# A change to a kernel

A Trainium2 kernel in raw Bass. Each change is traced through the code before it is run; then its result is given, and at the end why.

## The inputs

The reference program's inputs, by name, type and shape:

~~~text
L0_attn_X: float32 [4, 512, 512]
L0_attn_ln_w: float32 [512]
L0_attn_ln_b: float32 [512]
L0_attn_W_in: float32 [512, 1536]
L0_attn_W_out: float32 [512, 512]
L0_ffn_gate_w: float32 [512, 64]
L0_ffn_bias: float32 [64]
L0_ffn_w_gate: float32 [64, 512, 192]
L0_ffn_w_up: float32 [64, 512, 192]
L0_ffn_w_down: float32 [64, 192, 512]
L0_ffn_ws_gate: float32 [512, 192]
L0_ffn_ws_up: float32 [512, 192]
L0_ffn_ws_down: float32 [192, 512]
~~~

## The kernel

This version passes the check below. Parts that the changes do not touch are left out, as marked.

~~~python
from contextlib import ExitStack
import concourse.bass as bass
import numpy as np
from concourse import mybir
F32 = mybir.dt.float32
F32R = mybir.dt.float32r
U32 = mybir.dt.uint32
ALU = mybir.AluOpType
ACT = mybir.ActivationFunctionType
AX = mybir.AxisListType.X
D = 512
T = 2048
NT = 16
B = 4
S = 512
NH = 16
DH = 32
E = 64
# ... lines 19 to 24 left out
ROW = D + E
EPS = 1e-5
BIG = 3.0e38
# ... lines 28 to 33 stand in the diff
NP = 8
C_ID, C_TK, C_N = 0, 128, 272
def shape_constants():
# ... lines 37 to 42 left out
    ang = np.repeat((np.arange(S, dtype=np.float32)[:, None] * inv[None, :]).astype(np.float32), 2, axis=-1)
    r = np.zeros((DH, 2, S), np.float32)
# ... lines 45 to 55 left out
def macaron_kernel(nc, X_in, ln_w, ln_b, W_in, W_out, gate_w, bias, w_gate, w_up, w_down,
# ... lines 57 to 59 left out
    with ExitStack() as ctx:
        base = 16 * 1024 + 128
        names = {}
        def at(name, off, shape, dt=F32):
            names[name] = names.get(name, 0) + 1
            return nc.alloc_sbuf_tensor_at(f"{name}_{names[name]}", shape, dt, offset=base + off)
        def sem(name):
            return ctx.enter_context(nc.semaphore(name))
        X = at("X", 0, [128, NT, D])
# ... lines 69 to 73 left out
        ps = [ctx.enter_context(nc.psum_tensor(f"ps{i}", [128, 2, 512], F32)) for i in range(4)]
        def bank(i):
            return ps[i // 2][:, i % 2, :]
        s_x = [sem(f"s_x{g}") for g in range(4)]
        s_c, s_ln, s_fw, s_gw = sem("s_c"), sem("s_ln"), sem("s_fw"), sem("s_gw")
        s_wqk, s_wv, s_rp, s_wo = sem("s_wqk"), sem("s_wv"), sem("s_rp"), sem("s_wo")
        ya_d, yb_d, yc_d = [nc.dram_tensor(n, [T, D], F32, kind="Internal").ap() for n in ("ya_d", "yb_d", "yc_d")]
        AW = 156 * KB
        wqk = at("wqk", AW, [128, 2, 4, 2, 128], F32R)
        wv = [at("wv", AW + 16 * KB, [128, 4, D], F32R), at("wv", 131 * KB, [128, 4, D], F32R)]
        wout = at("wout", AW + 24 * KB, [128, 4, D])
        rp = at("rp", AW + 32 * KB, [128, 2, S])
        AT = 35 * KB
        St = [at("St", AT + 16 * KB * j, [98, 2, 4, S], F32R) for j in range(3)]
        xT = [at("xT", AT + 48 * KB + 8 * KB * j, [128, 4, S], F32R) for j in range(2)]
        V = [at("V", AT + 64 * KB + 8 * KB * j, [128, 4, D]) for j in range(2)]
# ... lines 90 to 95 stand in the diff
        t2 = at("t2", o + 4 * KB, [128, 2, S])
        ZH = [at("ZH", o + 8 * KB + 2 * KB * j, [128, D]) for j in range(2)]
# ... lines 98 to 105 left out
        OP, NM = [at("sm", o + 608 + 64 * j, [128, NT]) for j in range(2)]
        VEa, SQa, TMa = [at("sm", AW + 48 * KB + 128 * j, [128, 2, NT]) for j in range(3)]
# ... lines 108 to 114 stand in the diff
        s_m = [sem(f"s_m{j}") for j in range(3)]
        a_ones, a_add, a_fill = sem("a_ones"), sem("a_add"), sem("a_fill")
        a_bs, a_mv, a_ve, a_ln, a_sq, a_rs, a_stat = [sem("a_" + x) for x in ("bs", "mv", "ve", "ln", "sq", "rs", "stat")]
        a_zh, a_xz, a_tt, a_xF, a_xh, a_xT = [sem("a_" + x) for x in ("zh", "xz", "tt", "xF", "xh", "xT")]
        a_Vmm, a_V, a_P, a_shuf, a_rot, a_cos, a_qk = [sem("a_" + x) for x in ("Vmm", "V", "P", "shuf", "rot", "cos", "qk")]
# ... lines 120 to 127 stand in the diff
        s_dn = [sem(f"s_dn{r}") for r in range(NR)]
        s_xn = [sem(f"s_xn{r}") for r in range(8)]
        s_buf = [sem(f"s_buf{r}") for r in range(NB)]
        s_w, s_y = sem("s_w"), sem("s_y")
# ... lines 132 to 134 left out
        f_bs, f_mv, f_ve, f_ln, f_sq, f_rs, f_xn, f_tr, f_xT, f_lg = [sem("f_" + x) for x in (
            "bs", "mv", "ve", "ln", "sq", "rs", "xn", "tr", "xT", "lg")]
# ... lines 137 to 139 left out
        f_bT, f_bTs, f_gt, f_gu, f_sg, f_h, f_d, f_ev = [sem("f_" + x) for x in ("bT", "bTs", "gt", "gu", "sg", "h", "d", "ev")]
        class Ffn:
            def __init__(f, n, y, ring_at, gw_at, ws_at, A1, A2):
                f.n, f.y = n, y
                f.ring = [(at("gu", g * KB, [128, 4, 4, F]), at("wd", d * KB, [128, 3, D])) for g, d in ring_at]
                f.gw = at("gw", gw_at * KB, [128, 4, E])
                f.wsgu = at("wsgu", ws_at * KB, [128, 2, 4, F])
                f.wsd = at("wsd", (ws_at + 6) * KB, [128, 2, D])
                A1, A2 = A1 * KB, A2 * KB
                f.xnT = at("xnT", A1, [128, 4, T])
                f.XN = at("XN", A1 + 32 * KB, [128, 4, D])
# ... lines 151 to 191 left out
        f1 = Ffn(0, (ya_d, yb_d), [(g, g + 12) for g in (46, 64, 82, 100, 0, 166)] + [(18, 184), (190, 158)], 35, 36, 118, 158)
        f2 = Ffn(1, (o_rows, yc_d), [(36, 48), (107, 119), (125, 137), (143, 18), (0, 12), (165, 177), (183, 24), (54, 157)], 66, 56, 67, 157)
        def stored(e, f, i):
            n = len(f.xn)
            e.wait_ge(s_xn[i % n], 32 * f.n + 16 * (i // n + 1))
        def scattered(e, f, x):
            e.wait_ge(s_out[x % 2], 16 * (E // 2 * f.n + x // 2 + 1))
        has = {}
        turned = []
        def turn(e, who, empty, value):
            has[who] = (len(turned) + 1) % 2
            if len(turned) >= 2:
                e.wait_ge(*turned[-2])
            turned.append((empty, value))
            return bank(has[who])
        def pe_tile(e, f, i):
            e.wait_ge(f_xn, 16 * f.n + i + 1)
            if f.n == 0 and i == 0:
                e.wait_ge(s_c, 32)
            bk = turn(e, (f.n, "xT", i), f_xT, 16 * f.n + i + 1)
# ... lines 212 to 223 left out
        def pe_shared_up(e, f, gq, parts=(0, 1, 2)):
# ... lines 225 to 235 left out
            if 1 in parts:
                for c in range(4):
                    for w, o in ((gate, 0), (up, 64)):
                        t = e.matmul(bank(br)[o:o + 64, :], w[:, c, 128:F], x[:, c, :], start=(c == 0), stop=(c == 3),
                                     tile_position=(0, o), skip_group_check=True)
# ... lines 241 to 244 left out
        def pe_shared_down(e, f, gq, pairs=(0, 1)):
            h = f.hTs[gq % 2]
            for r in pairs:
# ... lines 248 to 257 left out
                e.matmul(bank(0), h[0:64, 1, a], f.wsd[0:64, 1, :], start=False, stop=True, tile_position=(0, 0),
                         skip_group_check=True).then_inc(f_dn, 1)
                e.matmul(bank(1), h[64:128, 1, b], f.wsd[64:128, 1, :], start=True, stop=False, tile_position=(64, 0),
                         skip_group_check=True)
                e.matmul(bank(1), h[:, 0, b], f.wsd[:, 0, :], start=False, stop=True, skip_group_check=True).then_inc(f_dn, 1)
# ... lines 263 to 269 left out
        def pe_first(e, f):
            e.wait_ge(f_fst, f.n + 1)
            e.transpose(bank(4)[0:CAP, 0:E], f.first[:, :], cst[0:E, C_ID:C_ID + E]).then_inc(f_fT, 1)
# ... lines 273 to 295 left out
        def pe_gate_up(e, f, q):
# ... lines 297 to 303 left out
            for m in range(2):
                bk = ps[1 + q % 2 * 2][:, m, :]
                for j in range(3):
                    for c in range(4):
                        for k in range(2):
                            t = e.matmul(bk[64 * k:64 * k + 64, CAP * j:CAP * j + CAP], gu[:, 2 * k + m, c, j:F:3],
                                         f.bufT[(2 * q + k) % 4][:, c, :], start=(c == 0), stop=(c == 3),
                                         tile_position=(0, 64 * k), skip_group_check=True)
                t.then_inc(f_gu, 1)
        def pe_down(e, f, q):
# ... lines 314 to 320 left out
            for j in range(3):
                for k in range(2):
                    p = slice(64 * k, 64 * k + 64)
                    t = e.matmul(bank(4 + k)[0:CAP, :], f.h[q % 2][p, CAP * j:CAP * j + CAP], wd[p, j, :], start=(j == 0),
                                 stop=(j == 2), tile_position=(64 * k, 0), skip_group_check=True)
                    if j == 2:
                        t.then_inc(f_d, 1)
# ... lines 328 to 337 left out
        def pe_atile(e, i):
            e.wait_ge(a_zh, i + 1)
            bk = turn(e, ("xF", i), a_xF, i + 1)
            for c in range(4):
                t = e.transpose(bk[:, 128 * c:128 * c + 128], ZH[i % 2][:, c:D:4], ident)
            t.then_inc(a_tt, 1)
        def pe_value(e, i, third):
            j = i % 4
# ... lines 346 to 352 stand in the diff
                c, (x, y) = n // 3, parts[n % 3]
                t = e.matmul(bk, xT[y][:, c, 128 * j:128 * j + 128], wv[x][:, c, :], start=(n == 0), stop=(n == 11))
            if third == 2:
                t.then_inc(a_Vmm, 1)
        def pe_project(e, u, k, third):
            b = u // 4
# ... lines 359 to 379 stand in the diff
            e.wait_ge(a_lse, u + 1)
            bk = turn(e, ("mh", u), a_mhl, u + 1)
            for qt in range(4):
                t = e.transpose(bk[0:4, 128 * qt:128 * qt + 128], Ls[:, qt, :], ident)
            t.then_inc(a_rows, 1)
        def pe_expo(e, u, j):
            d, hl, kt = St[u % 3], j % 4, j // 4
            n = 16 * u + j
            if j == 0:
                for h in range(4):
# ... lines 390 to 395 stand in the diff
                     start=True, stop=True).then_inc(a_ST, 1)
        def pe_weigh(e, u, kt):
# ... lines 398 to 401 left out
            for hl in range(4):
                n = 16 * u + 4 * kt + hl
                h = 4 * (u % 4) + hl
                e.wait_ge(a_exp, n + 1)
                t = e.matmul(bank(6)[32 * hl:32 * hl + 32, :], V[b % 2][:, kt, DH * h:DH * h + DH], PT[n % NP][:, :],
                             start=(kt == 0), stop=(kt == 3), tile_position=(0, 32 * hl), skip_group_check=True)
            t.then_inc(a_pv, 1)
        def pe_result(e, i, cs=range(4)):
            b, j = i // 4, i % 4
            if 0 in cs:
                if j == 0:
                    e.wait_ge(s_wo, 16)
                turn(e, ("x2", i), a_x2, i + 1)
            bk = bank(has["x2", i])
            for c in cs:
                if j == 0:
                    e.wait_ge(a_dr, 4 * b + c + 1)
                t = e.matmul(bk, cT[(4 * b + c) % 5][:, 128 * j:128 * j + 128], wout[:, c, :], start=(c == 0), stop=(c == 3))
            if 3 in cs:
                t.then_inc(a_O, 1)
# ... lines 422 to 435 stand in the diff
        def scores_at(j):
            return [s for s in range(16) if (j == 0 or s * 13 > 16 * (j - 1)) and s * 13 <= 16 * j]
        filled = []
        def pe_fill(e):
            filled.append(1)
            bk = turn(e, ("fill", len(filled)), a_fill, len(filled))
            e.matmul(bk[:, 0:C_N], ident, cst[:, :], start=True, stop=True).then_inc(a_fill, 1)
        def pe_busy(e, n):
            for _ in range(n):
                e.matmul(bank(2)[:, 0:C_N], ident, cst[:, :], start=True, stop=True)
        def pe_attention(e):
            pe_busy(e, 25)
# ... lines 448 to 454 stand in the diff
                    pe_logits(e, f2, 11)
                for j in range(16):
                    if u == NU - 1 and 2 <= j < 14:
                        pe_tile(e, f2, j - 2)
                    if u == NU - 1 and 6 <= j:
                        for i in {14: (8, 9), 15: (10,)}.get(j, (j - 6,)):
                            pe_logits(e, f2, i)
                    if nxt:
                        for s in scores_at(j):
                            pe_scores(e, u + 1, s)
                    if now and j >= 3:
                        pe_expo(e, u, j - 3)
                    if back and j < 3:
# ... lines 468 to 485 stand in the diff
                        e.wait_ge(a_exp, 16 * NU)
                        pe_shared_up(e, f2, 0, (0,))
                    if j in T_AT[:len(new)]:
                        pe_atile(e, new[T_AT.index(j)])
                    for h, at_ in ((0, FIRST), (1, SECOND)):
                        if j in at_:
                            third = at_.index(j)
                            if val is not None:
                                pe_value(e, val + h, third)
                            if result_of(u, h) is not None:
                                pe_result(e, result_of(u, h), ((0, 1), (2,), (3,))[third])
# ... lines 497 to 502 left out
                    if nxt and j == 15:
                        pe_rows(e, u + 1)
                    if u == NU and j in (8, 10, 12, 14):
                        pe_result(e, u - 4 + (j - 8) // 2)
        def pe_warm(e, n):
            for _ in range(n):
                e.matmul(bank(7), X[:, 0, 0:128], X[:, 0, :], start=True, stop=True)
# ... lines 510 to 547 left out
        def act_tile(e, f, i):
            e.wait_ge(f_tr, 16 * f.n + i + 1)
            if f.n and i == 0:
                e.wait_ge(a_ST, 16 * (NU - 1))
                e.wait_ge(a_Vmm, NT)
                e.wait_ge(a_P, 2 * NU)
            e.copy(f.xnT[:, :, 128 * i:128 * i + 128],
                   bank(has[f.n, "xT", i]).rearrange("p (c t) -> p c t", c=4)).then_inc(f_xT, 1)
# ... lines 556 to 560 left out
        def act_shared_down(e, f, gq, js=range(4)):
            for j in js:
                i = 4 * gq + j
                e.wait_ge(f_dn, 16 * f.n + i + 1)
                if i < 4:
                    stored(e, f, NT - len(f.xn) + i)
                else:
                    e.wait_ge(s_ys[i % 4], 64 * f.n + 16 * (i // 4))
                e.activation(f.XN[:, i % 4, :], bank(i % 2), ACT.Copy, scale=0.5).then_inc(f_shc, 1)
# ... lines 570 to 578 stand in the diff
            SC, W = f.R[0][:, :, :], f.R[5][:, :, :]
# ... lines 580 to 589 left out
            e.dma_start(f.xn_d[:, D:ROW].rearrange("(i p) e -> p i e", p=128), W).then_inc(s_w, 16)
# ... lines 591 to 593 left out
        def act_experts(e, f):
            for st in range(E // 2 + 1):
                if st < E // 2:
                    for x in (2 * st, 2 * st + 1):
                        e.wait_ge(f_bT, 64 * f.n + x + 1)
                        if st >= 2:
                            e.wait_ge(f_gu, 64 * f.n + 2 * (st - 2) + 2)
                        e.copy(f.bufT[x % 4][:, :, :], bank(x % 2)[:, 0:4 * CAP].rearrange("p (c t) -> p c t", c=4)).then_inc(f_bTs, 1)
                        if x >= 8:
                            e.wait_ge(f_ev, 64 * f.n + x - 7)
                        e.copy(f.gt[:, x % 8:x % 8 + 1], f.buf[x % NB][:, D + x:D + x + 1]).then_inc(f_gt, 1)
                q = st - 1
                if q >= 0:
                    e.wait_ge(f_gu, 64 * f.n + 2 * q + 1)
# ... lines 608 to 619 left out
        def act_atile(e, i):
# ... lines 621 to 623 left out
            if i >= 4:
                e.wait_ge(a_xT, i - 3)
            for c in range(4):
                t = e.activation(xF[i % 4][:, c, :], bank(has["xF", i])[:, 128 * c:128 * c + 128], ACT.Identity,
                                 bias=lnb[:, c:c + 1], scale=lnw[:, c:c + 1])
            t.then_inc(a_xF, 1)
        def act_split(e, u, k):
            e.wait_ge(a_qk, 2 * u + k + 1)
            if k == 0 and u:
                for h in range(4):
                    e.wait_ge(s_st[(u - 1) % 3][h], 48 * ((u - 1) // 3 + 1))
            e.copy(hi(k), lo(k)).then_inc(a_hi, 1)
        def act_scores(e, u, j):
            hl, qt = j // 4, j % 4
            n = 16 * u + j
            bk = bank((4, 5, 7)[n % 3])
            e.wait_ge(a_max, n + 1)
            e.activation(bk, bk, ACT.Exp, bias=Mx[:, qt, hl:hl + 1], accum_out=Dn[:, qt, hl:hl + 1]).then_inc(a_den, 1)
        def act_log(e, u):
            e.wait_ge(a_den, 16 * u + 16)
            if u:
                e.wait_ge(a_lse, u)
            e.activation(Ln[:, :, :], Dn[:, :, :], ACT.Ln).then_inc(a_log, 1)
        def act_expo(e, u, j):
            n = 16 * u + j
# ... lines 649 to 654 stand in the diff
            if u >= 3:
                e.wait_ge(a_ST, 16 * (u - 2))
            for j in range(2):
                e.dma_start(St[u % 3][96 + j:97 + j, 0, :, :].bitcast(F32), mh[:, j, :].bitcast(F32)).then_inc(s_m[u % 3], 16)
        def stack(e, u, hs=range(4)):
            e.wait_ge(a_lo, 2 * u + 2)
            if u >= 3:
                e.wait_ge(a_ST, 16 * (u - 2))
            for j in hs:
                for s_, x in enumerate((slice(1, 3), slice(1, 4, 2), slice(0, 3, 2))):
                    e.dma_start(St[u % 3][32 * s_:32 * s_ + 32, :, j, :].bitcast(F32),
                                HL[32 * j:32 * j + 32, x, :].bitcast(F32)).then_inc(s_st[u % 3][j], 16)
        def act_attention(e):
            e.preload_act_table(ACT.Sqrt)
            act_stats(e, 0)
# ... lines 670 to 676 stand in the diff
                    if u == NU - 2 and j == 9:
                        act_root(e, f2, 0)
                    if u == NU - 1 and 2 <= j < 14:
# ... lines 680 to 684 left out
                    if nxt:
                        for s in scores_at(j):
                            act_scores(e, u + 1, s)
                    if far and j in S_AT:
# ... lines 689 to 702 stand in the diff
            e.dma_start(lnw[:, :], ln_w.rearrange("(p c) -> p c", c=4)).then_inc(s_ln, 16)
            e.dma_start(lnb[:, :], ln_b.rearrange("(p c) -> p c", c=4)).then_inc(s_ln, 16)
# ... lines 705 to 720 stand in the diff
            for r in range(2):
# ... lines 722 to 760 left out
        def dve_tile(e, f, i):
            e.wait_ge(f_rs, f.rooted(i))
            n = len(f.xn)
            if i >= n:
                e.wait_ge(f_xT, 16 * f.n + i - n + 1)
                stored(e, f, i - n)
            e.tensor_scalar(f.xn[i % n].rearrange("p (c q) -> p c q", c=4), X[:, i, :].rearrange("p (q c) -> p c q", c=4),
                            f.MV[:, i, 0:1], f.RS[:, i:i + 1], ALU.subtract, ALU.mult).then_inc(f_xn, 1)
        def pairs(ap, r):
            return ap.rearrange("p (a b t) -> p a b t", a=2, b=2)[:, :, r, :]
        def dve_shared_mul(e, f, gq):
# ... lines 772 to 777 left out
            e.tensor_tensor(f.hTs[gq % 2][:, 0, :], f.sgs[:, 0, :], bank(bu), ALU.mult)
            for r in range(2):
                t = e.tensor_tensor(pairs(f.hTs[gq % 2][64 * r:64 * r + 64, 1, :], r), pairs(f.sgs[0:64, 1, :], r),
# ... lines 781 to 789 stand in the diff
            e.tensor_copy(wqk[:, 0, :, :, :], qkr[:, :, :, :]).then_inc(w_hi, 1)
        def dve_route(e, f):
# ... lines 792 to 799 left out
            def part(ap, o, m, j):
# ... lines 801 to 808 stand in the diff
            h1, l1 = part(P1, 0, 128, 4), part(P1, 512, 128, 4)
# ... lines 810 to 817 left out
            e.tensor_tensor(u2, l1[:, :, 0::2], l1[:, :, 1::2], ALU.max).then_inc(f_step, 1)
# ... lines 819 to 824 stand in the diff
            e.wait_ge(f_step, 15 * f.n + 5)
# ... lines 826 to 887 left out
            e.tensor_scalar(f.tokf[:, :], bank(4)[0:CAP, 0:E], float(T), float(T), ALU.is_gt, ALU.mult).then_inc(f_tokd, 1)
            e.wait_ge(f_tokd, 2 * f.n + 1)
            e.scalar_tensor_tensor(out=f.tok[:, :], in0=f.tokf[:, :], scalar=float(T), in1=bank(4)[0:CAP, 0:E],
                                   op0=ALU.add, op1=ALU.subtract).then_inc(f_tokd, 1)
        def dve_experts(e, f):
            for q in range(E // 2 + 1):
                if q < E // 2:
                    if q >= 2:
                        e.wait_ge(f_d, 64 * f.n + 2 * (q - 2) + 2)
# ... lines 897 to 902 stand in the diff
                        e.wait_ge(f_gt, 64 * f.n + x + 1)
                        if x >= NO:
                            scattered(e, f, x - NO)
                        elif x == 4:
                            for r in range(4):
                                e.wait_ge(s_ys[r], 64 * f.n + 64)
                        e.tensor_scalar(f.osb[x % NO][:, :], bank(4 + x % 2)[0:CAP, :], f.gt[:, x % 8:x % 8 + 1],
                                        None, ALU.mult).then_inc(f_ev, 1)
        def dve_stat(e, i):
            if i < 4:
                e.wait_ge(s_y0[i], 32)
                e.tensor_tensor(X[:, i, :], X[:, i, :], Y1[:, i, :], ALU.add).then_inc(a_add, 1)
            else:
                e.wait_ge(a_mv, i - 3)
            e.wait_ge(a_add, i + 1)
            e.bn_stats(BSa[:, i % 4, :], X[:, i, :]).then_inc(a_bs, 1)
            e.wait_ge(a_bs, i + 1)
            e.bn_aggr(MVa[:, i, :], BSa[:, i % 4, :]).then_inc(a_mv, 1)
        def dve_spreads(e, k):
            g = slice(4 * k, 4 * k + 4)
# ... lines 923 to 932 left out
        def dve_center(e, i):
# ... lines 934 to 936 left out
            e.tensor_scalar(ZH[i % 2][:, :], X[:, i, :], MVa[:, i, 0:1], RSa[:, 1, i:i + 1], ALU.subtract, ALU.mult).then_inc(a_zh, 1)
        def dve_halve(e, i):
            b, cols = i // 4, slice(128 * (i % 4), 128 * (i % 4) + 128)
            if b and i % 4 == 0:
                e.wait_ge(a_P, 8 * b)
                e.wait_ge(a_Vmm, 4 * b)
            e.wait_ge(a_xF, i + 1)
            e.tensor_copy(xT[0][:, :, cols], xF[i % 4][:, :, :]).then_inc(a_xh, 1)
            e.wait_ge(a_xh, i + 1)
            e.tensor_tensor(xT[1][:, :, cols], xF[i % 4][:, :, :], xT[0][:, :, cols].bitcast(F32), ALU.subtract).then_inc(a_xT, 1)
        def dve_value(e, i):
            b, j = i // 4, i % 4
            e.wait_ge(a_Vmm, i + 1)
            if b >= 2 and j == 0:
                e.wait_ge(a_pv, 4 * (4 * b - 5) + 4)
            e.tensor_copy(V[b % 2][:, j, :], bank(has["V", i])).then_inc(a_V, 1)
        def dve_project(e, u, k):
            bk = bank(has["P", u, k])
            e.wait_ge(a_P, 2 * u + k + 1)
            if u:
                e.wait_ge(a_qk, 2 * (u - 1) + k + 1)
            e.stream_shuffle(t2[:, k, :], bk, [i ^ 1 for i in range(32)]).then_inc(a_shuf, 1)
            if u == 0 and k == 0:
                e.wait_ge(s_rp, 16)
# ... lines 961 to 966 stand in the diff
            e.tensor_tensor(t2[:, k, :], t2[:, k, :], rp[:, 1, :], ALU.mult).then_inc(a_rot, 1)
            e.wait_ge(a_rot, 2 * u + k + 1)
            e.wait_ge(a_cos, 2 * u + k + 1)
            e.tensor_tensor(lo(k), lo(k), t2[:, k, :], ALU.add).then_inc(a_qk, 1)
        def rest(e, u, k):
            e.wait_ge(a_hi, 2 * u + k + 1)
            e.tensor_tensor(HL[:, 3 * k, :], lo(k), hi(k).bitcast(F32), ALU.subtract).then_inc(a_lo, 1)
        def dve_scores(e, u, j):
            hl, qt = j // 4, j % 4
            n = 16 * u + j
            e.wait_ge(a_sc, n + 1)
            if j == 0 and u:
                e.wait_ge(a_lse, u)
                e.wait_ge(a_den, 16 * u)
            e.tensor_reduce(Mx[:, qt, hl:hl + 1], bank((4, 5, 7)[n % 3]), AX, ALU.max, negate=True).then_inc(a_max, 1)
        def dve_lse(e, u):
            e.wait_ge(a_log, u + 1)
            if u:
                e.wait_ge(a_rows, u)
            e.tensor_tensor(Ls[:, :, :], Mx[:, :, :], Ln[:, :, :], ALU.subtract).then_inc(a_lse, 1)
        def dve_drain(e, u):
# ... lines 988 to 990 left out
            e.tensor_copy(cT[u % 5][:, :], bank(6)).then_inc(a_dr, 1)
        def dve_rows(e, u):
# ... lines 993 to 995 left out
            e.tensor_copy(mh[:, 0, :], bank(has["mh", u])[0:4, :]).then_inc(a_mhh, 1)
            e.wait_ge(a_mhh, u + 1)
            e.tensor_tensor(mh[:, 1, :], bank(has["mh", u])[0:4, :], mh[:, 0, :].bitcast(F32), ALU.subtract).then_inc(a_mhl, 1)
        def dve_result(e, i):
# ... lines 1000 to 1002 left out
            e.tensor_tensor(X[:, i, :], X[:, i, :], bank(has["x2", i]), ALU.add).then_inc(a_x2, 1)
        def dve_attention(e):
            for i in range(4):
                dve_stat(e, i)
# ... lines 1007 to 1010 left out
            dve_halve(e, 0)
# ... lines 1012 to 1018 stand in the diff
                    if u == NU - 2 and j == 8:
                        dve_spread(e, f2, 0)
                    if u == NU - 2 and j == 11:
                        dve_root(e, f2, 0, False)
                    if u == NU - 2 and j > 11:
# ... lines 1024 to 1029 stand in the diff
                        for s in scores_at(j):
                            dve_scores(e, u + 1, s)
                    if nxt and j == 15:
                        dve_lse(e, u + 1)
                    if back and j == 7:
# ... lines 1035 to 1058 stand in the diff
                    if val is not None and j in (10, 14):
                        dve_value(e, val + (10, 14).index(j))
                    if j in (10, 14) and result_of(u, (10, 14).index(j)) is not None:
                        dve_result(e, result_of(u, (10, 14).index(j)))
                    if j + 1 in T_AT[:len(new)]:
                        dve_center(e, new[T_AT.index(j + 1)])
                    if new_halves(u) is not None and j in H_AT:
                        dve_halve(e, new_halves(u) + H_AT.index(j))
                    if j == 11 and u + 3 < NU:
                        dve_weights(e, u + 3)
                    if u == NU and j in (8, 10, 12, 14):
                        dve_result(e, u - 4 + (j - 8) // 2)
                        dve_moments(e, f2, u - 4 + (j - 8) // 2)
                    if u == NU and j == 12:
# ... lines 1073 to 1075 left out
        def dve(e):
# ... lines 1077 to 1079 left out
            for g in range(4):
# ... lines 1081 to 1085 left out
                    dve_spread(e, f1, k)
                if g < 3:
# ... lines 1088 to 1096 stand in the diff
            dve_route(e, f2)
            dve_experts(e, f2)
        def gather(e, f, x):
# ... lines 1100 to 1102 left out
            elif x == 0:
# ... lines 1104 to 1106 left out
                for i in range(NT - len(f.xn), NT):
                    stored(e, f, i)
# ... lines 1109 to 1144 left out
        def pool_add(e, i):
            if i % 4 == 0:
                e.wait_ge(s_yx[i // 4], 32)
            e.tensor_tensor(X[:, i, :], X[:, i, :], Y1[:, i, :], ALU.add).then_inc(a_add, 1)
        def pool_weights(e, u):
# ... lines 1150 to 1180 stand in the diff
                    if j - 14 in range(len(new)):
                        pool_residual(e, new[j - 14])
# ... lines 1183 to 1196 left out
        def load(e, f, q):
            load_up(e, f, q)
            load_down(e, f, q)
        def load_up(e, f, q):
            gu = f.ring[q % NR][0]
            x = slice(2 * q, 2 * q + 2)
            for c in (slice(0, 2), slice(2, 4)):
# ... lines 1204 to 1220 left out
        def store_xn(e, f, i):
            e.wait_ge(f_xn, 16 * f.n + i + 1)
            e.dma_start(f.xn_d[128 * i:128 * i + 128, 0:D], f.xn[i % len(f.xn)]).then_inc(s_xn[i % len(f.xn)], 16)
        def sp_experts(e, f):
            e.wait_ge(f_kT, f.n + 1)
            e.wait_ge(s_w, 16 * f.n + 16)
            load(e, f, NR - 3)
            e.wait_ge(f_tokd, 2 * f.n + 2)
            e.wait_ge(f_hs, 4 * f.n + 4)
            if f.n:
                load_up(e, f, NR - 2)
# ... lines 1232 to 1237 stand in the diff
                    load_up(e, f, q)
                if q > NR:
                    e.wait_ge(f_d, 64 * f.n + 2 * (q - 1 - NR) + 2)
                    load_down(e, f, q - 1)
        def fetch(e, u):
# ... lines 1243 to 1253 stand in the diff
                e.dma_start(x[:, 4 * g:4 * g + 4, :], y[512 * g:512 * g + 512, :].rearrange("(i p) d -> p i d", p=128)).then_inc(s_yx[g], 16)
        def sp_attention(e):
            for i in range(4):
                for y, x in ((ya_d, X), (yb_d, Y1)):
                    e.dma_start(x[:, i, :], y[128 * i:128 * i + 128, :]).then_inc(s_y0[i], 16)
# ... lines 1259 to 1265 stand in the diff
                            store_xn(e, f2, i)
                    if u == NU - 1 and 5 <= j < 14:
                        store_xn(e, f2, j - 2)
                    if j == 6 and u + 3 < NU:
# ... lines 1270 to 1279 stand in the diff
                        e.wait_ge(a_ST, 16 * (NU - 1))
# ... lines 1281 to 1287 left out
        def sp(e):
            for g in range(4):
                e.dma_start(X[:, 4 * g:4 * g + 4, :],
                            x_rows[512 * g:512 * g + 512, :].rearrange("(i p) d -> p i d", p=128)).then_inc(s_x[g], 16)
                if g == 0:
# ... lines 1293 to 1305 stand in the diff
            load_up(e, f1, 6)
            sp_experts(e, f1)
# ... lines 1308 to 1311 left out
            for i in range(12, NT):
                store_xn(e, f2, i)
            e.wait_ge(a_O, NT)
            for q in range(3):
                load(e, f2, q)
            e.wait_ge(s_y, 128)
            for q in (3, 4):
                load(e, f2, q)
# ... lines 1320 to 1342 left out
~~~

## The check

Each version is built for the chip and then run in the instruction-level simulator with its race detector on. The run must end, and the outputs must be finite and agree with the reference within bounds. A version can fail by a data race, a semaphore race, a deadlock, NaN or inf, wrong values, a read of memory that it has not written, or a refusal by the build. The simulator fills memory that was never written with NaN and refuses most reads of bytes that still belong to an earlier tile. The race detector takes semaphore waits and drains, with what follows from them, as order. Queue order serves between TensorE's matmuls and transposes, except in the row-tile case below; on another engine it does not order a compute instruction's write after an earlier compute instruction's read, whatever the distance. It also counts as data races, when nothing orders them, two engines on one PSUM bank and 32-partition quadrant, reads included; two matmuls from different row tiles of one tiling mode into one bank and quadrant; and two Pool instructions in which different Q7 cores both read or both write the same 16 partitions, the cores being counted from each operand's start partition. A wait on an engine's compute instruction covers its earlier compute instructions. Most reads of SBUF or PSUM bytes last written under another tensor's name are refused, padding included.

## Change 1, to the kernel above

~~~diff
--- before.py
+++ after.py
@@ -28,6 +28,7 @@
 KB = 1024
 NR, NB, NO = 8, 6, 8
 NU = 4 * B
+NDIR = 4
 R_MASK, R_V8, R_REP, R_KEY = 12, 13, 14, 15
 R_SEL, R_SELW, R_WTS = 1, 2, 3
 MARK = 2.0e38
@@ -90,6 +91,7 @@
         PT = [at("PT", AT + 80 * KB + 2 * KB * j, [128, S]) for j in range(NP)]
         Y1 = at("Y1", AT + 16 * KB, [128, NT, D])
         HL = at("HL", AT + 104 * KB, [128, 4, S], F32R)
+        HX = at("HX", AT + 104 * KB, [128, 4, S])
         o = AW + 36 * KB
         cT = [at("cT", AT + 112 * KB + 2 * KB * j, [128, S]) for j in range(4)] + [at("cT", o + 12 * KB, [128, S])]
         mh = at("mh", o, [4, 2, S], F32R)
@@ -108,7 +110,7 @@
         def hi(k):
             return HL[:, 1 + k, :]
         def lo(k):
-            return HL[:, 3 * k, :].bitcast(F32)
+            return HX[:, 3 * k, :]
         s_y0 = [sem(f"s_y0{i}") for i in range(4)]
         s_yx = [sem(f"s_yx{g}") for g in range(4)]
         s_st = [[sem(f"s_st{j}_{h}") for h in range(4)] for j in range(3)]
@@ -120,8 +122,9 @@
         a_hi, a_lo, a_sc, a_max, a_den, a_log, a_lse = [sem("a_" + x) for x in ("hi", "lo", "sc", "max", "den", "log", "lse")]
         a_rows, a_mhh, a_mhl = [sem("a_" + x) for x in ("rows", "mhh", "mhl")]
         a_ST, a_exp, a_pv, a_dr, a_O, a_x2 = [sem("a_" + x) for x in ("ST", "exp", "pv", "dr", "O", "x2")]
-        qk0 = at("qk0", 35 * KB, [128, 4, 2, 128])
-        v0 = at("v0", 39 * KB, [128, 4, D])
+        wq = [at("wq", (100 + 8 * u) * KB, [128, 2, 4, 2, 128], F32R) for u in range(2)]
+        wqr = [at("wqr", (104 + 8 * u) * KB, [128, 4, 2, 128]) for u in range(2)]
+        v0 = at("v0", 35 * KB, [128, 4, D])
         qkr = at("qkr", AW + 4 * KB, [128, 4, 2, 128])
         w_hi, w_lo = sem("w_hi"), sem("w_lo")
         s_gu = [sem(f"s_gu{r}") for r in range(NR)]
@@ -346,7 +349,7 @@
             if third == 0:
                 e.wait_ge(a_xT, i + 1)
                 if i == 0:
-                    e.wait_ge(w_lo, 2)
+                    e.wait_ge(w_lo, 3)
                 turn(e, ("V", i), a_V, i + 1)
             bk = bank(has["V", i])
             for n in range(4 * third, 4 * third + 4):
@@ -359,21 +362,34 @@
             if third == 0:
                 if k == 0:
                     e.wait_ge(a_xT, 4 * b + 4)
-                    e.wait_ge(w_lo, u + 2 if u else 1)
-                turn(e, ("P", u, k), a_cos, 2 * u + k + 1)
+                    e.wait_ge(w_lo, u + 2 if u > 1 else u + 1)
+                if u == 1:
+                    has["P", u, k] = (3, 6)[k]
+                else:
+                    turn(e, ("P", u, k), a_cos, 2 * u + k + 1)
+            w = wqk if u > 1 else wq[u]
             bk = bank(has["P", u, k])
             for n in range(4 * third, 4 * third + 4):
                 c, (x, y) = n // 3, parts[n % 3]
-                t = e.matmul(bk, wqk[:, x, c, k, :], xT[y][:, c, :], start=(n == 0), stop=(n == 11))
+                t = e.matmul(bk, w[:, x, c, k, :], xT[y][:, c, :], start=(n == 0), stop=(n == 11))
             if third == 2:
                 t.then_inc(a_P, 1)
         def pe_scores(e, u, j):
             d, hl, qt = St[u % 3], j // 4, j % 4
             n = 16 * u + j
-            if qt == 0:
+            if n < NDIR:
+                e.wait_ge(a_lo, 2)
+            elif qt == 0:
                 e.wait_ge(s_st[u % 3][hl], 48 * (u // 3 + 1))
             if n >= 3:
                 e.wait_ge(a_den, n - 2)
+            if n < NDIR:
+                p = slice(32 * hl, 32 * hl + 32)
+                for m, (x, y) in enumerate(((1, 2), (1, 3), (0, 2))):
+                    t = e.matmul(bank((4, 5, 7)[n % 3]), HL[p, x, 128 * qt:128 * qt + 128], HL[p, y, :], start=(m == 0),
+                                 stop=(m == 2), tile_position=(32 * hl, 0), skip_group_check=True)
+                t.then_inc(a_sc, 1)
+                return
             e.matmul(bank((4, 5, 7)[n % 3]), d[0:96, 0, hl, 128 * qt:128 * qt + 128], d[0:96, 1, hl, :],
                      start=True, stop=True).then_inc(a_sc, 1)
         def pe_rows(e, u):
@@ -390,6 +406,8 @@
                     e.wait_ge(s_st[u % 3][h], 48 * (u // 3 + 1))
                 e.wait_ge(s_m[u % 3], 32 * (u // 3 + 1))
                 e.wait_ge(a_ones, min(u, 2) + 1)
+                if u == 0:
+                    e.wait_ge(a_cos, 4)
             if n >= 2:
                 e.wait_ge(a_exp, n - 1)
             e.matmul(bank(2 + j % 2), d[0:98, 1, hl, 128 * kt:128 * kt + 128], d[0:98, 0, hl, :],
@@ -422,14 +440,14 @@
         S_AT, T_AT, H_AT = (5, 8), (6, 10), (7, 9, 11, 13)
         FIRST, SECOND = (7, 8, 9), (11, 12, 13)
         MOMENTS = {6: (0, 1), 7: (2, 3), 10: (4, 5), 11: (6, 7), 14: (8, 9, 10, 11)}
-        SPREADS, NORMS, ROOTS = ((-2, 12), (1, 2), (4, 2)), ((-2, 13), (1, 3), (4, 3)), ((-1, 2), (1, 5), (4, 5))
+        SPREADS, NORMS, ROOTS = ((0, 0), (1, 2), (4, 2)), ((0, 2), (1, 3), (4, 3)), ((0, 4), (1, 5), (4, 5))
         STATS = {0: 8, 3: 12}
         def new_tiles(u):
-            return (4, 5) if u == -1 else (u + 6,) if 0 <= u and u + 6 < NT else ()
+            return (2 * u + 4, 2 * u + 5) if u < 2 else (u + 6,) if u + 6 < NT else ()
         def new_halves(u):
             return u + 3 if u > 0 and u % 4 == 1 and u + 3 < NT else None
         def new_values(u):
-            v = u + 2 if u > 0 and u % 4 == 2 else u + 3 if u > 0 and u % 4 == 3 else None
+            v = 2 if u == 0 else u + 2 if u % 4 == 2 else u + 3 if u > 0 and u % 4 == 3 else None
             return v if v is not None and v < NT else None
         def result_of(u, h):
             return u - 4 - u % 4 + 2 * (u % 4) + h if 4 <= u < NU and u % 4 < 2 else None
@@ -448,7 +466,20 @@
             for i in range(4):
                 pe_atile(e, i)
                 pe_busy(e, (2, 1, 1, 4)[i])
-            for u in range(-2, NU + 1):
+            for u in range(2):
+                for k in range(2):
+                    for third in range(3):
+                        pe_project(e, u, k, third)
+            for third in range(3):
+                pe_value(e, 0, third)
+            for j in range(16):
+                pe_scores(e, 0, j)
+                if j % 2:
+                    pe_busy(e, 1)
+            for third in range(3):
+                pe_value(e, 1, third)
+            pe_rows(e, 0)
+            for u in range(NU + 1):
                 now, nxt, far, back = 0 <= u < NU, 0 <= u + 1 < NU, 0 <= u + 2 < NU, 0 <= u - 1 < NU
                 new, val = new_tiles(u), new_values(u)
                 if u == NU:
@@ -468,18 +499,9 @@
                         pe_expo(e, u - 1, j + 13)
                     if far and j < 6:
                         pe_project(e, u + 2, j // 3, j % 3)
-                    if u == NU - 2 and j < 14 or u == NU - 1 and j < 3 or u in (0, 1) and j in FIRST + SECOND:
+                    if u == NU - 2 and j < 14 or u == NU - 1 and j < 3 or u == 1 and j in FIRST + SECOND:
                         pe_fill(e)
                         pe_fill(e)
-                    if u == -2 and j in (8, 9):
-                        for third in range(3):
-                            pe_value(e, j - 8, third)
-                    if u == -2 and j == 15:
-                        pe_busy(e, 5)
-                    if u == -1 and j in (6, 7, 9, 11, 13, 15):
-                        pe_busy(e, 1)
-                    if u == -1 and 8 <= j < 14:
-                        pe_value(e, (j - 2) // 3, (j - 2) % 3)
                     if back and j == 6:
                         pe_weigh(e, u - 1, 3)
                     if u == NU and j == 6:
@@ -570,9 +592,10 @@
                 e.wait_ge(f_shc, 16 * f.n + i + 1)
                 e.dma_start(f.y[1][128 * i:128 * i + 128, :], f.XN[:, i % 4, :]).then_inc(s_ys[i % 4], 16)
         def act_first_weights(e):
+            for u in range(2):
+                e.wait_ge(s_wqk, 32 * u + 32)
+                e.copy(wq[u][:, 0, :, :, :], wqr[u][:, :, :, :]).then_inc(w_hi, 1)
             e.wait_ge(f_d, E)
-            e.wait_ge(s_wqk, 32)
-            e.copy(wqk[:, 0, :, :, :], qk0[:, :, :, :]).then_inc(w_hi, 1)
             e.wait_ge(s_wv, 16)
             e.copy(wv[0][:, :, :], v0[:, :, :]).then_inc(w_hi, 1)
         def act_route(e, f):
@@ -649,6 +672,8 @@
             e.wait_ge(a_ST, n + 1)
             if n >= NP:
                 e.wait_ge(a_pv, (n - NP) // 4 + 1)
+            elif n == 0:
+                e.wait_ge(a_P, 4)
             e.activation(PT[n % NP][:, :], bank(2 + j % 2), ACT.Exp).then_inc(a_exp, 1)
         def fill(e, u):
             e.wait_ge(a_mhl, u + 1)
@@ -670,7 +695,16 @@
             e.preload_act_table_set("natural_log_exp_and_others")
             for i in range(4):
                 act_atile(e, i)
-            for u in range(-2, NU + 1):
+            for k in range(2):
+                act_split(e, 0, k)
+            stack(e, 0, (1, 3))
+            for j in range(16):
+                act_scores(e, 0, j)
+                if j in (10, 13):
+                    act_split(e, 1, (10, 13).index(j))
+            act_log(e, 0)
+            fill(e, 0)
+            for u in range(NU + 1):
                 now, nxt, far, back = 0 <= u < NU, 0 <= u + 1 < NU, 0 <= u + 2 < NU, 0 <= u - 1 < NU
                 new = new_tiles(u)
                 for j in range(16):
@@ -689,14 +723,10 @@
                         act_split(e, u + 2, S_AT.index(j))
                     if (u, j) in NORMS:
                         act_stats(e, 1 + NORMS.index((u, j)))
-                    if u == -2 and j == 9:
-                        stack(e, 0, (1, 3))
                     if j in T_AT[:len(new)]:
                         act_atile(e, new[T_AT.index(j)])
                     if nxt and j == 14:
                         act_log(e, u + 1)
-                    if u == -1 and j == 15:
-                        fill(e, 0)
         def act(e):
             e.dma_start(cst[:, :], consts).then_inc(s_c, 16)
             e.dma_start(biasb[:, :], bias.partition_broadcast(128)).then_inc(s_c, 16)
@@ -705,16 +735,20 @@
             act_root(e, f1, 0)
             for i in range(4):
                 act_tile(e, f1, i)
+                store_xn(e, f1, i)
             act_root(e, f1, 1)
             act_root(e, f1, 2)
             for i in range(4, 8):
                 act_tile(e, f1, i)
+                store_xn(e, f1, i)
             act_root(e, f1, 3)
             for i in range(8, 12):
                 act_tile(e, f1, i)
+                store_xn(e, f1, i)
             e.preload_act_table(ACT.Sigmoid)
             for i in range(12, 16):
                 act_tile(e, f1, i)
+                store_xn(e, f1, i)
             act_route(e, f1)
             act_experts(e, f1)
             act_first_weights(e)
@@ -781,9 +815,12 @@
                                     pairs(bank(br)[64:128, :], r), ALU.mult)
             t.then_inc(f_hs, 1)
         def dve_first_weights(e):
-            e.wait_ge(w_hi, 1)
-            e.tensor_tensor(wqk[:, 1, :, :, :], qk0[:, :, :, :], wqk[:, 0, :, :, :].bitcast(F32), ALU.subtract).then_inc(w_lo, 1)
-            e.wait_ge(w_hi, 2)
+            for u in range(2):
+                e.wait_ge(w_hi, u + 1)
+                e.tensor_tensor(wq[u][:, 1, :, :, :], wqr[u][:, :, :, :], wq[u][:, 0, :, :, :].bitcast(F32),
+                                ALU.subtract).then_inc(w_lo, 1)
+        def dve_value_weights(e):
+            e.wait_ge(w_hi, 3)
             e.tensor_tensor(wv[1][:, :, :], v0[:, :, :], wv[0][:, :, :].bitcast(F32), ALU.subtract).then_inc(w_lo, 1)
         def dve_weights(e, u):
             e.wait_ge(s_wqk, 32 * u + 32)
@@ -801,8 +838,6 @@
                 return flat(ap)[:, o:o + m * j].rearrange("p (m j) -> p m j", j=j)
             if not f.n:
                 e.wait_ge(s_c, 32)
-                for i in range(NT - 4, NT):
-                    stored(e, f, i)
             e.wait_ge(f_sc, f.n + 1)
             e.tensor_tensor(SB, SC, biasb[:, :].unsqueeze(1).to_broadcast([128, NT, E]), ALU.add).then_inc(f_step, 1)
             s8 = grp(SB)
@@ -819,6 +854,9 @@
             e.wait_ge(f_step, 15 * f.n + 3)
             e.tensor_tensor(l2, l2, u2, ALU.max).then_inc(f_step, 1)
             e.wait_ge(f_step, 15 * f.n + 4)
+            if not f.n:
+                for i in range(NT - 4, NT):
+                    stored(e, f, i)
             e.tensor_tensor(h3, h2[:, :, 0], h2[:, :, 1], ALU.max)
             e.tensor_tensor(l3, h2[:, :, 0], h2[:, :, 1], ALU.min)
             e.tensor_tensor(u3, l2[:, :, 0], l2[:, :, 1], ALU.max).then_inc(f_step, 1)
@@ -897,6 +935,8 @@
                     e.wait_ge(f_gu, 64 * f.n + 2 * q + 2)
                     e.wait_ge(f_sg, 32 * f.n + q + 1)
                     e.tensor_tensor(f.h[q % 2][:, :], f.sg[q % 2][:, :], ps[1 + q % 2 * 2][:, 1, 0:3 * CAP], ALU.mult).then_inc(f_h, 1)
+                if q == E // 2 and not f.n:
+                    dve_first_weights(e)
                 if q:
                     for x in (2 * q - 2, 2 * q - 1):
                         e.wait_ge(f_d, 64 * f.n + x + 1)
@@ -961,6 +1001,8 @@
             if u and k == 0:
                 for h in range(4):
                     e.wait_ge(s_st[(u - 1) % 3][h], 48 * ((u - 1) // 3 + 1))
+            if u == 1 and k == 0:
+                e.wait_ge(a_sc, NDIR)
             e.tensor_tensor(lo(k), bk, rp[:, 0, :], ALU.mult).then_inc(a_cos, 1)
         def rotate(e, u, k):
             e.wait_ge(a_shuf, 2 * u + k + 1)
@@ -1012,7 +1054,22 @@
             dve_center(e, 3)
             for i in range(1, 4):
                 dve_halve(e, i)
-            for u in range(-2, NU + 1):
+            for k in range(2):
+                dve_project(e, 0, k)
+                rotate(e, 0, k)
+            for k in range(2):
+                rest(e, 0, k)
+            dve_value(e, 0)
+            for j in range(16):
+                dve_scores(e, 0, j)
+                if j in (5, 7):
+                    dve_project(e, 1, (5, 7).index(j))
+                if j == 11:
+                    dve_weights(e, 2)
+            dve_lse(e, 0)
+            for i in range(4, 7):
+                dve_stat(e, i)
+            for u in range(NU + 1):
                 now, nxt, far, back = 0 <= u < NU, 0 <= u + 1 < NU, 0 <= u + 2 < NU, 0 <= u - 1 < NU
                 new, val = new_tiles(u), new_values(u)
                 for j in range(16):
@@ -1024,6 +1081,9 @@
                         dve_tile(e, f2, j - 12)
                     if now and j == 0:
                         dve_rows(e, u)
+                    if u == 0 and j == 0:
+                        dve_value(e, 1)
+                        dve_stat(e, 7)
                     if u == NU - 1 and 2 <= j < 10:
                         dve_tile(e, f2, j + 2)
                     if nxt:
@@ -1035,24 +1095,12 @@
                         dve_drain(e, u - 1)
                     if far and j in (3, 6):
                         dve_project(e, u + 2, (3, 6).index(j))
-                    if u == -2 and j in (3, 6):
-                        rotate(e, 0, (3, 6).index(j))
-                    if u == -2 and j == 7:
-                        for k in range(2):
-                            rest(e, 0, k)
-                    if u == -2 and j in (8, 9):
-                        dve_value(e, j - 8)
-                    if u == -2 and j in (8, 10):
-                        for i in range(j - 4, j - 2):
-                            dve_stat(e, i)
                     if u in STATS and j in (1, 4, 8, 12):
                         dve_stat(e, STATS[u] + (1, 4, 8, 12).index(j))
                     if (u, j) in SPREADS:
                         dve_spreads(e, 1 + SPREADS.index((u, j)))
                     if (u, j) in ROOTS:
                         dve_norms(e, 1 + ROOTS.index((u, j)))
-                    if u == -1 and j in (11, 14):
-                        dve_value(e, (j - 5) // 3)
                     if j == 3:
                         for i in MOMENTS.get(u, ()):
                             dve_moments(e, f2, i)
@@ -1088,9 +1136,9 @@
                     dve_root(e, f1, g + 1, False)
             dve_route(e, f1)
             dve_experts(e, f1)
-            dve_first_weights(e)
             for r in range(2):
                 scattered(e, f1, E - 2 + r)
+            dve_value_weights(e)
             dve_attention(e)
             dve_root(e, f2, 2)
             dve_tile(e, f2, 15)
@@ -1150,31 +1198,34 @@
             e.wait_ge(w_hi, u + 2)
             e.tensor_tensor(wqk[:, 1, :, :, :], qkr[:, :, :, :], wqk[:, 0, :, :, :].bitcast(F32), ALU.subtract).then_inc(w_lo, 1)
         def pool_attention(e):
-            e.wait_ge(w_lo, 2)
             e.memset(St[0][96:98, 1, :, :].bitcast(F32), 1.0).then_inc(a_ones, 1)
             e.wait_ge(a_ones, 1)
-            e.wait_ge(a_xT, 4)
+            e.wait_ge(a_lo, 2)
             for i in range(4, 8):
                 pool_add(e, i)
             e.wait_ge(a_add, 8)
+            for k in range(2):
+                rotate(e, 1, k)
+            for k in range(2):
+                rest(e, 1, k)
+            pool_weights(e, 2)
             e.memset(St[1][96:98, 1, :, :].bitcast(F32), 1.0).then_inc(a_ones, 1)
             e.wait_ge(a_ones, 2)
-            for u in range(-2, NU + 1):
+            for i in range(8, NT):
+                pool_add(e, i)
+            e.wait_ge(a_add, NT)
+            e.memset(St[2][96:98, 1, :, :].bitcast(F32), 1.0).then_inc(a_ones, 1)
+            e.wait_ge(a_ones, 3)
+            for u in range(NU + 1):
                 far = 0 <= u + 2 < NU
                 new = new_tiles(u)
                 for j in range(16):
-                    if far and j in (3, 6) and u > -2:
+                    if far and j in (3, 6):
                         rotate(e, u + 2, (3, 6).index(j))
-                    if far and j in S_AT and u > -2:
+                    if far and j in S_AT:
                         rest(e, u + 2, S_AT.index(j))
                     if j == 12 and u + 3 < NU:
                         pool_weights(e, u + 3)
-                    if u == -1 and j == 10:
-                        for i in range(8, NT):
-                            pool_add(e, i)
-                        e.wait_ge(a_add, NT)
-                        e.memset(St[2][96:98, 1, :, :].bitcast(F32), 1.0).then_inc(a_ones, 1)
-                        e.wait_ge(a_ones, 3)
                     if u == 1 and j == 15:
                         for i in range(4):
                             pool_residual(e, i)
@@ -1232,6 +1283,8 @@
             load_down(e, f, NR - 2)
             e.wait_ge(f_shc, 16 * f.n + NT)
             load(e, f, NR - 1)
+            if not f.n:
+                value_weights(e)
             for q in range(NR, E // 2 + 1):
                 if q < E // 2:
                     e.wait_ge(f_gu, 64 * f.n + 2 * (q - NR) + 2)
@@ -1243,11 +1296,13 @@
             w = W_in.rearrange("(p c) n -> p c n", c=4)
             for k in range(2):
                 o = D * k + 128 * (u % 4)
-                to = (qkr if u else qk0)[:, :, k, :]
+                to = (qkr if u > 1 else wqr[u])[:, :, k, :]
                 e.dma_start(to, w[:, :, o:o + 128]).then_inc(s_wqk, 16)
         def first_weights(e):
-            e.wait_ge(f_gu, 2 * 24 + 2)
+            e.wait_ge(f_d, 2 * 27 + 2)
             fetch(e, 0)
+            fetch(e, 1)
+        def value_weights(e):
             e.dma_start(v0[:, :, :], W_in.rearrange("(p c) n -> p c n", c=4)[:, :, 2 * D:3 * D]).then_inc(s_wv, 16)
         def again(e, g):
             for y, x in ((ya_d, X), (yb_d, Y1)):
@@ -1259,7 +1314,12 @@
             e.dma_start(rp[:, :, :], rope).then_inc(s_rp, 16)
             again(e, 1)
             again(e, 2)
-            for u in range(-2, NU + 1):
+            stack(e, 0, (2, 0))
+            fetch(e, 2)
+            again(e, 3)
+            e.dma_start(wout[:, :, :], W_out.rearrange("(c p) n -> p c n", c=4)).then_inc(s_wo, 16)
+            stack(e, 1)
+            for u in range(NU + 1):
                 for j in range(16):
                     if u == NU - 2 and j == 15:
                         for i in range(3):
@@ -1270,10 +1330,7 @@
                         e.wait_ge(a_P, 2 * (u + 2) + 2)
                         fetch(e, u + 3)
                     if j == 8 and 0 <= u + 2 < NU:
-                        stack(e, u + 2, range(4) if u > -2 else (0, 2))
-                    if u == -2 and j == 9:
-                        again(e, 3)
-                        e.dma_start(wout[:, :, :], W_out.rearrange("(c p) n -> p c n", c=4)).then_inc(s_wo, 16)
+                        stack(e, u + 2)
                     if j == 0 and 0 < u < NU:
                         fill(e, u)
                     if u == NU - 1 and j == 1:
@@ -1293,13 +1350,12 @@
                     load_router(e, f1)
                 if g == 1:
                     load_shared(e, f1)
+            load(e, f1, 0)
+            load(e, f1, 1)
             for g in range(4):
-                for i in range(4 * g, 4 * g + 4):
-                    store_xn(e, f1, i)
-                if g < 3:
-                    load(e, f1, g)
                 e.wait_ge(s_x[g], 16)
                 keep(e, f1, g)
+            load(e, f1, 2)
             load(e, f1, 3)
             e.wait_ge(s_y, 64)
             load(e, f1, 4)
~~~

### Trace

1. Hunks in order.
   - NDIR = 4.
   - HX, an F32 tensor at HL's address. lo(k) now goes through HX.
   - wq[u] at 100/108 KB and wqr[u] at 104/112 KB replace qk0. v0 moves to 35 KB.
   - pe_value waits w_lo 3. pe_project waits w_lo 1 for u=0 and 2 for u=1, reads wq[u], and uses banks 3 and 6 for u=1.
   - pe_scores takes its first four scores straight from HL, in row tile 0.
   - pe_expo gains a wait on a_cos 4. act_expo gains one on a_P 4.
   - The loops for u = -2, -1 become straight prologues on PE, ACT, DVE, Pool and SP. The stats tables move.
   - act_first_weights waits s_wqk 32, then 64.
   - store_xn for f1 moves from SP to ACT.
   - dve_first_weights splits. One half goes inside dve_experts, the other is dve_value_weights.
   - dve_route's stored waits move down. dve_project(1,0) waits a_sc 4.
   - Pool loses the w_lo 2 wait. sp_experts issues value_weights.
   - first_weights waits f_d 56 and fetches both 0 and 1. The loads of f1 rings 0 to 2 move.

2. Does HX break the rule on tensor names? dve_project and rotate write slots 0 and 3 as HX, and act_split and rest read them as HX. rest then writes `HL[:, 3 * k, :]` and act_split writes HL slots 1 and 2. stack and the direct matmuls read HL only after a_lo 2. The last writer's name matches at each read, so this closes.

3. Are the direct scores right? The pairs (1,2), (1,3), (0,2) are the slots that stack picks with `slice(1, 3), slice(1, 4, 2), slice(0, 3, 2)`. For n = 0..3, hl is 0, so every one uses partitions 0..31 and row tile 0. Bank 4 serves n=0 and n=3 from the same tile. The n=3 write waits a_den 1.
   HL is overwritten for u=1 first by `e.tensor_tensor(lo(k), bk, ...)`, after `e.wait_ge(a_sc, NDIR)`. act_split(1) waits a_qk 3, which comes later still. Closed.

4. Banks 3 and 6 for u=1. DVE reads them in dve_project(1,k). Bank 3 is next written by pe_expo(0, j=1), and bank 6 by pe_weigh(0,0), which PE issues later. Both stand behind `e.wait_ge(a_cos, 4)`, and each shuffle precedes its a_cos on DVE. pe_busy uses bank 2 only. Closed.

5. Bytes of wq.
   - Each wq[u] is 2*4*2*128*4 = 8 KB: wq[0] is 100..108, wq[1] is 108..116. wqr[0] is 104..108, the same bytes as wq[0][:,1], and the subtraction writes elementwise over its own input.
   - V[0] is 99..107. dve_value(0) waits a_Vmm 1, and pe_value(0) follows all four pe_project calls on PE.
   - PT[0] is 115..117 and act_expo n=0 waits a_P 4.
   - f1's ring 3 (gu 100..112, wd 112..118) is last used at q=27. `e.wait_ge(f_d, 2 * 27 + 2)` is 56, exactly q=27's downs. Placement closes.

6. v0 at 35..43 covers gw (35..36), wsgu (36..42) and 1 KB of wsd (42..46). value_weights follows the wait on f_shc 16, after all shared downs. Pool's memset of St[0][96:98, 1] covers 43..51, so it misses v0. It does touch old wsd and ring 0. The scatter code that would place Pool after the last experts is left out, so this is not decided here.

7. How does the first weights' semaphore count? fetch starts at line 1242, and its whole body from 1243 is printed: two DMAs for k = 0, 1, each `.then_inc(s_wqk, 16)`, with no wait. first_weights is now:
   - `e.wait_ge(f_d, 2 * 27 + 2)`
   - `fetch(e, 0)`
   - `fetch(e, 1)`

   So four DMAs can be in flight at once, all on s_wqk: 16 + 16 for wqr[0] and 16 + 16 for wqr[1].
   The reader is ACT: for u=0, `e.wait_ge(s_wqk, 32 * u + 32)` waits 32, then copies wqr[0]. For u=1 it waits 64.

8. Can only fetch(0) meet the value 32? All four are on the SP queue. The Trainium skill's DMA page says HWDGE completion is not FIFO per issuing engine. It also says two DMAs in flight that share a semaphore let a lower threshold pass on the later one's engine increments, and advises one semaphore per slot in flight. Here 32 can be reached by fetch(0)'s k=0 plus fetch(1)'s k=0, or by parts of all four. wqr[0][:, :, 1] may then not have landed when ACT copies it.
   Does anything hold fetch(1) back until ACT has passed 32? SP has no wait between the two calls. Before the change, fetch(1) ran in the u=-2 trip after `e.wait_ge(a_P, 2 * (u + 2) + 2)`, that is a_P 2. That follows w_lo 1, w_hi 1 and hence the wait on 32. The new code has no such link. The question stays open and becomes a finding.

9. Does the passing code tolerate this pattern elsewhere? s_x, s_xn, s_gu and s_yx are arrays per group or slot. Within one FFN, s_xn is reused only after dve_tile's stored wait on the previous tile in the slot. None of these printed semaphores has a threshold below what is in flight. For fetch(2), `stack(e, 0, (2, 0))` first waits a_lo 2, after the u=0 weights were consumed. It does not explicitly wait for 64, but ACT's w_hi 1 and 2 precede v0's copy and hence DVE's attention work. Only the pair 0/1 is exposed.

10. w_hi and w_lo. ACT increments w_hi to 3. dve_weights(2) makes it 4 after DVE's own wait on 3. w_lo reaches 3 on DVE, and Pool's fourth waits w_hi 4. Thresholds 1, 2, 3 and 4 each have one meaning.

11. Deadlock? At q=32 DVE waits w_hi 1 before evacuating experts 62 and 63. ACT needs s_wqk 32 and SP needs f_d 56, while DVE has already evacuated up to 61 at q=31. PE can reach f_d 64 without DVE's last trip. No cycle shows. In f1, ACT issues stores 0..3 before act_root 3, so DVE tiles 8..11 are not blocked by it.

12. dve_route's moved stored waits depend on where P1, SB and f.xn lie, and that is left out. No finding rests on it. Pool's adds 4..7 precede rest(1), so stack(1) over Y1 tiles 0..7 is ordered through a_lo 4.

13. Weighing. The banks, aliases and direct scores all close. The wait for 32 on s_wqk with 64 outstanding does not. It exists on every schedule, since SP has no wait between the fetches, and it is met at the end of the first FFN, before attention. The same gap leaves ACT's read of wqr[0] unordered, but its root is a threshold that different increments can meet. The forecast is a semaphore race.

Verdict before the run: it fails with a semaphore race (chance of passing: 7 in 100).

### Result

The version failed with a data race.

~~~text
RaceCondition: Single-core race (core 0)
WRITE(gu_5_116) without proper synchronization with prior op READ(X_1_49) which is PE instruction #6, but this WRITE is only synchronized with PE instructions through #0. The current op is SDMA packets on HWDGE queue of SP (qSPDynamicHW) engines 0,1,2,3,4,5,6,7,8,9,10,11,12,13,14,15 (#42 on engine 0).
Prior Instruction I-268 :  PE Matmult out=[dt.float32@ps3_set+512:[[1024, 128], [1, 512]]] in=[dt.float32@X_1_49_set:[[8192, 128], [1, 512]], dt.float32@X_1_49_set:[[8192, 128], [1, 128]]] start_tensor_calc=True stop_tensor_calc=True tile_size=(128, 128) tile_position=(0, 0) 
Current Instruction I-8460 :  SP DMACopy wait:S[s_y]>=64 out=[dt.float32@gu_5_116_set:[[3072, 128], [1536, 2], [1, 384]]] in=[dt.float32@in_L0_ffn_w_gate_set+786432:[[768, 128], [98304, 2], [1, 384]]] queue=qSPDynamicHW mode=Copy oob_is_err=True cce_op=AluOpType.bypass single_packet=False ant_dge_precooked=True  update:S[s_gu4]+=16
~~~

## Trying a fix

The message says that the SP load of ring 4 (`gu_5_116`, waiting only `s_y` 64) writes X bytes that a PE matmul of `pe_warm` reads, and SP is ordered only through PE #0. Ring 4 is at 0..18 KB and `X` at 0..32 KB. The removed `store_xn` loop on SP waited `f_xn` up to 16 before this load; `f_xn` follows `f_xT`, hence PE's transposes. Moving it to ACT took that order away, for DVE's reads of `X` and for `load_up(e, f1, 6)` at 18..30 KB too. One wait for `f_xn` 16 before ring 4 restores all and leaves rings 0 to 3 early. Step 8's finding also stands: `s_wqk` 32 can be met by parts of four DMAs, so ACT has to wait for all 64 first.

~~~diff
--- before.py
+++ after.py
@@ -593,6 +593,6 @@
                 e.dma_start(f.y[1][128 * i:128 * i + 128, :], f.XN[:, i % 4, :]).then_inc(s_ys[i % 4], 16)
         def act_first_weights(e):
+            e.wait_ge(s_wqk, 64)
             for u in range(2):
-                e.wait_ge(s_wqk, 32 * u + 32)
                 e.copy(wq[u][:, 0, :, :, :], wqr[u][:, :, :, :]).then_inc(w_hi, 1)
             e.wait_ge(f_d, E)
@@ -1358,4 +1358,5 @@
             load(e, f1, 2)
             load(e, f1, 3)
+            e.wait_ge(f_xn, NT)
             e.wait_ge(s_y, 64)
             load(e, f1, 4)
~~~

`f_xn` 16 stands after every DVE read of `X` in the first FFN and, through `f_xT`, after PE's warm-up, as the passing version had it. ACT now issues the stores that DVE needs, so the SP wait closes no cycle. At 64 all four weight DMAs are counted, and `fetch(e, 2)` follows `a_lo` 2, hence that wait. The remaining risk is a further fault in left-out code, such as Pool's memset or the moved `stored` waits. Chance of passing: 66 in 100.

The patched version failed with a data race.

~~~text
RaceCondition: Serialization hazard (Pool instruction with Q7 core 6 writing SBUF partitions 96-111 then Pool instruction with Q7 core 0 writing SBUF partitions 96-111): the earlier instruction is Pool instruction #148 and engine Pool is only synchronized with Pool instructions through #145 when the current instruction issues; two Q7 cores both reading, or both writing, the same 16 SBUF partitions at the same time can corrupt data and hang the Pool engine (seen on trn2 hardware). Make the Pool engine wait for the earlier instruction's completion before it issues the current one.
Earlier instruction:
I-15410 :  PL TensorTensor wait:S[w_hi]>=4 out=[dt.float32r@wqk_1_54_set+1024:[[2048, 128], [1, 1024]]] in=[dt.float32@qkr_1_107_set:[[1024, 128], [1, 1024]], dt.float32@wqk_1_54_set:[[2048, 128], [1, 1024]]] op=AluOpType.subtract  update:S[w_lo]++1
Current instruction:
[cut]
~~~

### A second try, on top of the first

The first fault is gone: the run is in the attention prologue, past the FFN loads. A second fault, which it hid, now shows. Pool #148, the subtraction into `wqk_1_54` that waits `w_hi` 4, is `pool_weights(e, 2)`; its core 6 writes partitions 96-111. The current instruction is cut, but core 0 on 96-111 fits the next one, the memset of `St[1][96:98, 1]`, whose cores count from 96. Pool is synchronised only through #145. The change moved the rotations, rests and `pool_weights(e, 2)` between `e.wait_ge(a_add, 8)` and that memset, so the wait no longer covers the instruction before it. Pool must wait for #148's own increment, the fourth of `w_lo` after DVE's three; this covers the rests too. `St[0]` follows no Pool compute in the attention, and `St[2]` has `a_add` 16.

~~~diff
--- before.py
+++ after.py
@@ -1210,4 +1210,5 @@
                 rest(e, 1, k)
             pool_weights(e, 2)
+            e.wait_ge(w_lo, 4)
             e.memset(St[1][96:98, 1, :, :].bitcast(F32), 1.0).then_inc(a_ones, 1)
             e.wait_ge(a_ones, 2)
~~~

The fourth `w_lo` comes only from #148, since DVE's three precede the `w_hi` 4 that it waits for, so the wait covers it and every earlier Pool compute instruction. Pool waits on its own issued instruction, so no cycle arises, and the next `w_lo` increment is issued later by Pool itself. Behind it, the `a_ones` waits hold as before. The risk left is a third fault later in the attention, in the rearranged trips or in left-out lines. Chance of passing: 66 in 100.

The patched version passed the check.

The passing run, not made on a chip, confirms that the `f_xn` and `w_lo` waits clear the two reported races; the patch cures them. It tested the `s_wqk` wait of 64 not alone. Ring 4's early load and an ACT copy before `fetch(e, 1)` lands are given up. "Pool must wait for #148's own increment", or drain in its place, holds only for the memset where it now stands: with its wait on `a_ones` 2 it could also return to directly behind `e.wait_ge(a_add, 8)`. That `pe_warm` precedes the transposes rests on left-out lines.

## Why change 1 failed

The deciding rule is the check's: a DMA's write needs a chain of waits or drains, with what follows from them, from an engine's earlier read of the same bytes. Before the change, the waits inside the `store_xn` calls on SP supplied it; by the message, the wait on `s_y` left SP unordered behind PE's read of `X`. As far as the printed lines show, the chip is exposed too, through `dve_tile`'s reads if not the warm-up's: the Trainium skill's overview says engines synchronise only through semaphores. For Pool, the check asks for completion between writes of the same 16 partitions by different cores, which `a_add` 8 gave while it stood directly before the memset.

The trace in hindsight. Step 1 listed both that the loads of f1's rings 0 to 2 move and that the stores go to ACT, but no later step asked which waits left SP with them. Step 11 looked at the moved stores only for deadlock. The question to ask was what still holds back ring 4, at (0, 12), over the tiles of `X` that `dve_tile` reads.

Step 13 weighed only the `s_wqk` gap and forecast a semaphore race, where the run reported a data race on `X`. Step 8's finding rests on printed lines: increments of `fetch(e, 1)` are ordered neither after ACT's wait for 32 nor after the increments of `fetch(e, 0)`. No run reported it: the first run stopped at the race on `X`, and the later ones already had the wait for 64. In the patched version ACT waits for 64 before both copies.

The Pool hazard was never visited, though step 1 lists the Pool prologue and step 12 follows its adds and `rest`. The first try's run reported it; its current instruction is cut, so the memset is inferred, and the passing run bears that out. New full-height work came between a completion wait and a memset that starts at partition 96, and Pool's program order does not hold its cores together. The hazard is real on trn2.

To carry over. When stores move from one queue to another, list the waits inside them and check everything later on the old queue that relied on them. When Pool work is inserted before a Pool instruction with an operand that starts at another partition, check for a completion wait between them wherever different cores would both read, or both write, the same 16 partitions.
